# A change to a kernel

A Trainium2 kernel in raw Bass. Each change is traced through the code before it is run; then its result is given, and at the end why.

## The inputs

The reference program's inputs, by name, type and shape:

~~~text
x: float32 [10000, 512]
src: int32 [15000]
dst: int32 [15000]
L0_gnn_W_l: float32 [512, 512]
L0_gnn_W_r: float32 [512, 512]
L0_gnn_att: float32 [8, 64]
L0_gnn_bias: float32 [512]
L0_ffn_Wr: float32 [512, 8]
L0_ffn_br: float32 [8]
L0_ffn_W1: float32 [8, 512, 32]
L0_ffn_b1: float32 [8, 32]
L0_ffn_W2: float32 [8, 32, 512]
L0_ffn_b2: float32 [8, 512]
L1_gnn_W: float32 [512, 512]
L1_gnn_b: float32 [512]
L1_ffn_hash_proj: float32 [4, 512, 64]
L1_ffn_W1: float32 [64, 512, 32]
L1_ffn_W2: float32 [64, 32, 512]
~~~

## The kernel

This version passes the check below. Parts that the changes do not touch are left out, as marked.

~~~python
import numpy as np
from contextlib import ExitStack
import concourse.bass as bass
from concourse import mybir
from concourse.alu_op_type import AluOpType as ALU
ACT = mybir.ActivationFunctionType
F32 = mybir.dt.float32
BF16 = mybir.dt.bfloat16
I32 = mybir.dt.int32
U32 = mybir.dt.uint32
AX = mybir.AxisListType
P = 128
N, D = 10000, 512
E = 15000
H, C = 8, 64
DK = D // P
NT = -(-N // P)
NP = NT * P
TAIL = N - (NT - 1) * P
CE = C + 1
XE = H * CE
AW = XE + H
EP, EC = 120, E // 120
ET = -(-E // P)
EQ = -(-ET // 4)
FL = EP * P
# ... lines 27 to 32 stand in the diff
SLOTS = -(-CAP // P)
WR = 6
LISTED = (2 * N + ME * (P - 1)) // P
# ... lines 36 to 51 left out
def gnn_ffn(nc, x, xTt, src, dst, Wl, Wr, att, gbias, Wc0, b1c, W2e, b2e, WT, bG, hashp, M1, M2, out):
    ctx = ExitStack()
    with ctx:
        def sb(name, shape, dt=F32, on=None):
            return (on or ctx).enter_context(nc.sbuf_tensor(name, shape, dt))
        phase = []
        def sem(name):
            phase.append(nc.alloc_semaphore(name=name))
            return phase[-1]
# ... lines 61 to 65 left out
        def sems(name, n):
            return [sem(f"{name}{i}") for i in range(n)]
        psum = ctx.enter_context(nc.psum_tensor("psum", [P, 8, 512], F32))
        bank = [psum[:, i, :] for i in range(8)]
        pair = [psum[:, 4 + 2 * i:6 + 2 * i, 0:XE // 2] for i in range(2)]
# ... lines 71 to 73 left out
        EO = nc.dram_tensor("edge_sums0", [NONE + 16, AW], F32).ap()
        X2 = nc.dram_tensor("x2_rows", [NP, D], F32).ap()
        GR = nc.dram_tensor("gcn_rows", [NP, D], F32).ap()
        EO2 = nc.dram_tensor("edge_sums1", [NONE + 16, D], F32).ap()
# ... lines 78 to 80 left out
        ident = sb("ident", [P, P])
# ... lines 82 to 84 left out
        mhalf = sb("mhalf", [P, NT])
# ... lines 86 to 88 left out
        wc = sb("wc", [P, DK, FC + NE])
# ... lines 90 to 98 left out
        deg1 = sb("deg1", [P, NT])
        dis = sb("dis", [P, NT])
# ... lines 101 to 103 left out
        ones = sb("ones", [P, P])
        attc = sb("attc", [P, DK])
        attw = sb("attw", [P, 2, DK, 4 * H])
        mk = sb("mk", [P, P])
        mkn = sb("mkn", [P, P])
        mrow = sb("mrow", [P, 2], I32)
# ... lines 110 to 125 left out
        def heads(a, w=C):
            return a.rearrange("p (h c) -> p h c", h=H)[:, :, 0:w]
# ... lines 128 to 204 left out
        with nc.Block() as block:
            @block.sync
            def _(sp):
                def load(t):
                    s, n = t % 4, TAIL if t == NT - 1 else P
                    if t >= 4:
                        sp.wait_ge(a_mm, t - 3)
                    sp.dma_start(xT[:, s, :, :].rearrange("p k n -> p (k n)"), row(xTt, t)).then_inc(a_lt[s], 16)
                    if t >= 4:
                        sp.wait_ge(a_bn, t - 3)
                        sp.wait_ge(a_xb, t - 3)
                    sp.dma_start(xa[0:n, s, :], row(x, t, n)).then_inc(a_ld[s], 16)
                def store(t):
                    s = t % 4
                    sp.wait_ge(a_xl, t + 1)
                    sp.dma_start(row(XL, t), xl[:, s, :]).then_inc(a_st[s], 16)
                    sp.wait_ge(a_xr, t + 1)
                    sp.dma_start(row(XR, t), xr[:, s, :]).then_inc(a_sr[s], 16)
                    sp.wait_ge(a_xb, t + 1)
                    sp.dma_start(row(XX, t), xb[:, s, :]).then_inc(a_sb[s], 16)
                tiles_in_turn(NT, ((0, load), (4, store)))
                sp.wait_ge(w_rest, 9 * 16)
                sp.wait_ge(c_st, 48)
                for s in range(4):
                    sp.wait_ge(a_st[s], 16 * len(range(s, NT, 4)))
                    sp.wait_ge(a_sr[s], 16 * len(range(s, NT, 4)))
                    sp.wait_ge(a_sb[s], 16 * len(range(s, NT, 4)))
# ... lines 232 to 282 left out
            def _(pool):
# ... lines 284 to 317 left out
                def root(t):
# ... lines 319 to 325 left out
                    pool.tensor_tensor(rs[:, s, :], ve[:, s, :], mhalf[:, 0:1], ALU.pow).then_inc(a_rs, 1)
# ... lines 327 to 331 left out
                    pool.tensor_tensor(xsc[:, s, 0:1], minus1[:], nm[:, s, :], ALU.subtract)
                    pool.tensor_tensor(xsc[:, s, 1:2], rs[:, s, :], one[:], ALU.add).then_inc(a_sc, 1)
                def att_mul(t):
# ... lines 335 to 338 left out
                    if t >= 2:
# ... lines 340 to 351 stand in the diff
                nc.vector.tensor_copy(ef[:], ei[:]).then_inc(c_ef, 1)
# ... lines 353 to 356 left out
                def centre(w, b, n):
                    dve.wait_ge(a_cs, n)
                    nc.vector.scalar_tensor_tensor(w[:], bank[b].unsqueeze(1).to_broadcast([P, DK, D]), -1.0 / D, w[:],
# ... lines 360 to 487 left out
            def _(pe):
# ... lines 489 to 518 left out
                def tables(t):
                    if t == 7:
                        pe.wait_ge(c_dg, 1)
                        nc.tensor.matmul(bank[1][:, 0:EP], ones[0:EP, :], dgf[:], start=True, stop=True).then_inc(c_dgm, 1)
                        for a, rows in enumerate((win[:, 1, 0:P], win[:, 0, 0:P])):
                            last = nc.tensor.transpose(bank[6][:, a * EP:(a + 1) * EP], rows, ident[0:EP, 0:EP])
# ... lines 525 to 536 left out
        ml = sb("ml", [P, AW])
        mg = sb("mg", [P, AW])
# ... lines 539 to 544 left out
        mT = sb("mT", [P, 8, DK, P], F32, pb)
        mR = sb("mR", [P, 8, DK, P], F32, pb)
        pf = sb("pf", [P, 2, P], F32, pb)
        mx = sb("mx", [P, 2, P], F32, pb)
# ... lines 549 to 551 left out
        vv = sb("vv", [P, 8, XE], F32, pb)
# ... lines 553 to 566 stand in the diff
                        sp.wait_ge(b_S, u - 1)
                    sp.dma_start(md[:, h, :, :].rearrange("p j c -> p (j c)"),
                                 FD[4 * u * P:4 * (u + 1) * P].partition_broadcast(P)).then_inc(b_md[h], 16)
                    if u >= 2:
                        sp.wait_ge(b_mx, u - 1)
                    sp.dma_start(rst[:, h, :], bass.AP(RRR.tensor, 4 * u * 2 * P, [[2 * P, 4], [0, P // 4], [1, 2 * P]]))\
                        .then_inc(b_rs[h], 16)
                def store(u):
# ... lines 575 to 589 stand in the diff
                    if w >= 16:
                        pool.wait_ge(b_v, w - 15)
                    pool.indirect_dma_start(gl[:, w % 16, :], None, XL, bass.IndirectOffsetOnAxis(idx[:, 0, w:w + 1], 0),
                                            bounds_check=NP - 1, oob_is_err=False).then_inc(b_gl[w % 16], 16)
                    if w >= 8:
                        pool.wait_ge(b_m, w - 7)
                    pool.indirect_dma_start(gr[:, w % 8, :], None, XR, bass.IndirectOffsetOnAxis(idx[:, 1, w:w + 1], 0),
                                            bounds_check=NP - 1, oob_is_err=False).then_inc(b_gr[w % 8], 16)
            @block.vector
            def _(dve):
                nc.vector.memset(ml[:], 0.0).then_inc(b_0, 1)
                nc.vector.memset(mg[:], 0.0).then_inc(b_0, 1)
# ... lines 602 to 626 left out
                def same_run(u):
                    h = u % 2
                    dve.wait_ge(b_md[h], 16 * (u // 2 + 1))
                    if u >= 2:
                        dve.wait_ge(b_s, 4 * (u - 1))
                    nc.vector.tensor_tensor(sm[:, h, :, :], md[:, h, :, :],
                                            kd[:, 4 * u:4 * u + 4].unsqueeze(2).to_broadcast([P, 4, P]),
                                            ALU.is_equal).then_inc(b_S, 1)
                def weigh(w):
                    u, j = w // 4, w % 4
                    dve.wait_ge(b_wt, u + 1)
                    if w >= 8:
                        dve.wait_ge(b_s, w - 7)
                    nc.vector.tensor_tensor(heads(vv[:, w % 8, :], CE)[:, :, 0:C], heads(gl[:, w % 16, :]),
                                            wt[:, u % 2, j, :].unsqueeze(2).to_broadcast([P, H, C]),
# ... lines 642 to 647 stand in the diff
                        if k == 1 and mid is not None:
# ... lines 649 to 651 left out
                        for w in old[k:k + 1]:
                            weigh(w)
                        if k == 0 and mid is not None:
# ... lines 655 to 661 stand in the diff
                    pe.wait_ge(b_m, w + 1)
                    if w >= 2:
                        pe.wait_ge(b_mT, w - 1)
                    tr4(bank[w % 2], me[:, w % 4, :]).then_inc(b_t, 1)
                def logits(u):
                    pe.wait_ge(b_mT, quad(u)[-1] + 1)
                    if u >= 2:
                        pe.wait_ge(b_mo, u - 1)
                    for a, rows in enumerate((mT, mR)):
                        for k in range(DK):
                            for w in quad(u):
                                j = w % 4
                                last = nc.tensor.matmul(bank[2 + u % 2][32 * j:32 * j + 32, 0:P], attw[:, a, k, :],
# ... lines 675 to 677 left out
                def weights(u):
# ... lines 679 to 681 left out
                    nc.tensor.transpose(bank[2 + h][:, 2 * P:3 * P], mx[:, h, :], ident[:]).then_inc(b_et, 1)
                def sums(w):
                    u, j = w // 4, w % 4
                    pe.wait_ge(b_S, u + 1)
                    pe.wait_ge(b_v, w + 1)
                    pe.wait_ge(b_wo, u + 1)
                    if w >= 2:
                        pe.wait_ge(b_r, w - 1)
                    for a in range(2):
                        last = nc.tensor.matmul(pair[w % 2][:, a, :], sm[:, u % 2, j, :],
                                                vv[:, w % 8, a * XE // 2:(a + 1) * XE // 2], start=True, stop=True)
                    last.then_inc(b_s, 1)
                for u in range(EQ + 2):
# ... lines 695 to 700 stand in the diff
                        if k == 3 and mid is not None:
                            weights(mid)
                        for w in old[k:k + 1]:
                            sums(w)
            @block.scalar
            def _(act):
                def turned(w):
                    act.wait_ge(b_t, w + 1)
                    if w >= 8:
                        act.wait_ge(b_at, w // 4 - 1)
                    act.activation(mR[:, w % 8, :, :].rearrange("p k n -> p (k n)"), bank[w % 2], ACT.Relu)
                    act.activation(mT[:, w % 8, :, :].rearrange("p k n -> p (k n)"), bank[w % 2], ACT.Copy)\
                        .then_inc(b_mT, 1)
                def expo(u):
                    h = u % 2
                    act.wait_ge(b_d, u + 1)
                    if u >= 2:
                        act.wait_ge(b_et, u - 1)
                    act.activation(ea[:, h, :], dd[:, h, :], ACT.Exp).then_inc(b_e, 1)
                def of_heads(a):
                    return a.rearrange("p (j m) -> p j m", j=4)[:, :, 0:H]
                def largest(u):
                    h = u % 2
                    act.wait_ge(b_et, u + 1)
                    if u >= 2:
                        act.wait_ge(b_v, 4 * (u - 1))
                    act.activation(wt[:, h, :, :], of_heads(bank[2 + h][:, P:2 * P]), ACT.Copy).then_inc(b_wt, 1)
                    if u >= 2:
                        act.wait_ge(b_s, 4 * (u - 1))
                    act.activation(vv[:, 4 * h:4 * h + 4, :].rearrange("p j (h c) -> p j h c", h=H)[:, :, :, C],
# ... lines 731 to 736 stand in the diff
                    act.wait_ge(b_s, w + 1)
                    act.activation(eo[:, u % 2, j, 0:XE].rearrange("p (a c) -> p a c", a=2), pair[w % 2], ACT.Copy)\
                        .then_inc(b_r, 1)
                for u in range(EQ + 2):
                    ws, mid, old = quad(u), u - 1 if 1 <= u <= EQ else None, quad(u - 2)
                    for k in range(4):
                        for w in ws[k:k + 1]:
# ... lines 744 to 746 left out
                        for w in old[k:k + 1]:
# ... lines 748 to 847 stand in the diff
        li = sb("li", [P, 4, D], F32, pc)
        mxn = sb("mxn", [P, 4, H], F32, pc)
        df = sb("df", [P, 2, 4, H], F32, pc)
        fe = sb("fe", [P, 2, 2, 4, H], F32, pc)
        rd = sb("rd", [P, 4, H], F32, pc)
# ... lines 853 to 863 left out
        hb = sb("hb", [P, 2, FC + NE], F32, pc)
# ... lines 865 to 867 left out
        hm = sb("hm", [P, 2, FC + P], F32, pc)
        hT = sb("hT", [P, 2, FC // P, P], F32, pc)
        hTb = sb("hTb", [P, 2, P], BF16, pc)
# ... lines 871 to 876 stand in the diff
         c_tr1, c_x1T, c_up, c_hb, c_m8, c_i8, c_ix, c_oh, c_hm, c_trh, c_hT, c_dn, c_x2, c_nm2, c_sq2, c_ve2, c_rs2,
         c_sc, c_gs, c_b2) = (
            sem("c_" + n) for n in ("mn df f s den rd w ta ts o ex xq x1 nm sq ve rs tr1 x1T up hb m8 i8 ix oh hm "
                                    "trh hT dn x2 nm2 sq2 ve2 rs2 sc gs b2").split())
# ... lines 881 to 897 left out
        with nc.Block() as block:
            @block.sync
            def _(sp):
                def load(t):
                    s = t % 4
                    if t >= 4:
                        sp.wait_ge(c_xq, t - 3)
                    sp.dma_start(xx[:, s, :], row(XX, t)).then_inc(c_ld[s], 16)
                    if t >= 4:
                        sp.wait_ge(c_ts, t - 3)
                    sp.dma_start(li[:, s, :], row(XL, t)).then_inc(c_ll[s], 16)
                def store_x2(t):
                    sp.wait_ge(c_x2, t + 1)
                    sp.dma_start(row(X2, t), x2[:, t % 12, :]).then_inc(c_sx[t % 12], 16)
                def store_g(t):
                    sp.wait_ge(c_gs, t + 1)
                    sp.dma_start(row(GR, t), gs[:, t % 6, :]).then_inc(c_sg[t % 6], 16)
                tiles_in_turn(NT, ((0, load), (16, store_x2), (26, store_g)))
                for s in range(12):
                    sp.wait_ge(c_sx[s], 16 * len(range(s, NT, 12)))
                for s in range(6):
                    sp.wait_ge(c_sg[s], 16 * len(range(s, NT, 6)))
            @block.gpsimd
            def _(pool):
# ... lines 922 to 948 left out
                def minus_mean2(b):
                    n = slice(0, last4(b) - 4 * b)
# ... lines 951 to 955 left out
                def root2(b):
                    n = slice(0, last4(b) - 4 * b)
# ... lines 958 to 960 left out
                    pool.wait_ge(c_ve2, b + 1)
# ... lines 962 to 967 stand in the diff
                    if t + 9 < NT:
                        edge_rows(t + 9)
                tiles_in_turn(NT, ((3, average), (9, pairwise(root1)), (6, pairwise(minus_mean1)), (15, fourwise(minus_mean2)),
# ... lines 971 to 976 stand in the diff
                dve.wait_ge(c_b2, 2)
                nc.vector.tensor_copy(b2m[:], b2r[:]).then_inc(c_b2, 1)
                dve.wait_ge(c_b2, 3)
                nc.vector.tensor_copy(b2p[32:64, :], b2m[32:64, :]).then_inc(c_b2, 1)
# ... lines 981 to 986 stand in the diff
                    return slice(4 * b, last4(b)), slice(0, last4(b) - 4 * b)
                def larger(b):
                    own, n = group(b)
# ... lines 990 to 993 left out
                    nc.vector.tensor_tensor(mxn[:, n, :], ai[:, ring4(b), XE:AW][:, n, :], selfa[:, own, :], ALU.max)\
                        .then_inc(c_mn, 1)
                def below(b):
                    own, n = group(b)
# ... lines 998 to 1004 left out
                def edge_share(b):
                    own, n = group(b)
# ... lines 1007 to 1009 left out
                def weight_sum(b):
                    own, n = group(b)
# ... lines 1012 to 1103 left out
                def slopes(b):
                    own, n = slice(4 * b, last4(b)), slice(0, last4(b) - 4 * b)
# ... lines 1106 to 1114 left out
                def shifts_up(b):
                    own, n = slice(4 * b, last4(b)), slice(0, last4(b) - 4 * b)
                    dve.wait_ge(c_sc, 3 * b + 2)
                    nc.vector.tensor_tensor(sB[:, b % 5, 6, n], sB[:, b % 5, 6, n], dis[:, own], ALU.add).then_inc(c_sc, 1)
                tiles_in_turn(NT, (
                    (11, hidden), (5, negative), (0, once(larger, 0)), (21, fourwise(slopes)), (11, best), (2, listed_part),
                    (0, once(below, 0)), (21, fourwise(shifts)), (11, its_number), (2, self_part),
                    (0, once(edge_share, 1)), (21, fourwise(shifts_up)), (11, number_f), (4, positive),
                    (0, once(weight_sum, 1)), (11, one_hot), (0, once(inverse, 1)), (14, add_experts), (11, routed),
# ... lines 1124 to 1129 stand in the diff
                    if t >= 2:
                        pe.wait_ge(c_x1T, t - 1)
                    tr4(bank[4 * (t % 2)], x1[:, t % 10, :]).then_inc(c_tr1, 1)
                def up(t):
# ... lines 1134 to 1136 left out
                    mm4(bank[1 + 4 * (t % 2)][:, 0:FC + NE], x1T[:, t % 2, :, :], wc).then_inc(c_up, 1)
                def turn_h(t):
# ... lines 1139 to 1142 left out
                    tr4(bank[2 + 4 * h], hm[:, h, :], FC // P + 1).then_inc(c_trh, 1)
                def down(t):
# ... lines 1145 to 1148 left out
                    for k in range(FC // P):
                        nc.tensor.matmul(bank[3 + 4 * h], hT[:, h, k, :], w2[:, k, :], start=(k == 0), stop=False)
                    nc.tensor.matmul(bank[3 + 4 * h], hTb[:, h, :], b2p[:], start=False, stop=True).then_inc(c_dn, 1)
# ... lines 1152 to 1157 stand in the diff
                    if b >= 2:
                        act.wait_ge(c_ts, 4 * (b - 1))
                        act.wait_ge(c_ta, 4 * (b - 1))
                    act.activation(fe[:, b % 2, :, n, :], df[:, :, n, :], ACT.Exp).then_inc(c_f, 1)
# ... lines 1162 to 1164 left out
                def exp_of(t):
# ... lines 1166 to 1168 left out
                    act.activation(mi[:, t % 2, :], oc[:, t % 3, :], ACT.Exp).then_inc(c_ex, 1)
# ... lines 1170 to 1198 left out
                def scaled(t):
# ... lines 1200 to 1202 left out
                    act.activation(gs[:, t % 6, :], x2[:, t % 12, :], ACT.Identity, scale=sum2(t, 5),
# ... lines 1204 to 1207 left out
        pd = ExitStack()
        nl = sb("nl", [P, D])
        ng = sb("ng", [P, D])
# ... lines 1211 to 1217 stand in the diff
            @block.sync
            def _(sp):
# ... lines 1220 to 1231 stand in the diff
                    if w >= 8:
                        pool.wait_ge(d_s, w - 7)
                    pool.indirect_dma_start(gg[:, w % 8, :], None, GR, bass.IndirectOffsetOnAxis(idx[:, 0, w:w + 1], 0),
                                            bounds_check=NP - 1, oob_is_err=False).then_inc(d_ld[w % 8], 16)
            @block.vector
            def _(dve):
                nc.vector.memset(nl[:], 0.0).then_inc(d_0, 1)
                nc.vector.memset(ng[:], 0.0).then_inc(d_0, 1)
                for u in range(EQ):
                    if u == 4:
                        dve.wait_ge(d_hs, 1)
                        nc.vector.scalar_tensor_tensor(hp[:], bank[7][:, 0:MH * ME].unsqueeze(1).to_broadcast([P, DK, MH * ME]),
                                                       -1.0 / D, hp[:], ALU.mult, ALU.add).then_inc(d_wc, 1)
                    if u == 6:
                        dve.wait_ge(d_ws, 1)
                        nc.vector.scalar_tensor_tensor(wg[:], bank[6].unsqueeze(1).to_broadcast([P, DK, D]), -1.0 / D, wg[:],
                                                       ALU.mult, ALU.add).then_inc(d_wc, 1)
                    dve.wait_ge(d_md, u + 1)
                    if u >= 2:
                        dve.wait_ge(d_s, 4 * (u - 1))
# ... lines 1252 to 1258 stand in the diff
                def heads_of(u):
                    if u >= 2:
                        pe.wait_ge(d_S, u - 1)
                    for j in range(4):
                        w = 4 * u + j
                        last = nc.tensor.matmul(bank[4 + u % 2][:, j * P:(j + 1) * P],
                                                ident[0:EP, w:w + 1].to_broadcast([EP, P]), win[:, 0, 0:P],
                                                start=True, stop=True)
                    last.then_inc(d_md, 1)
                heads_of(0)
                for w in range(ET):
# ... lines 1270 to 1276 left out
                    if w == 8:
                        for k in range(DK):
                            last = nc.tensor.matmul(bank[7][:, 0:MH * ME], ones[:], hp[:, k, :], start=(k == 0),
                                                    stop=(k == DK - 1))
                        last.then_inc(d_hs, 1)
                    if w == 14:
                        for k in range(DK):
                            last = nc.tensor.matmul(bank[6], ones[:], wg[:, k, :], start=(k == 0), stop=(k == DK - 1))
                        last.then_inc(d_ws, 1)
# ... lines 1286 to 1288 left out
            def _(act):
                for w in range(ET):
# ... lines 1291 to 1322 stand in the diff
        IDX = nc.dram_tensor("slot_tokens", [(ME * SLOTS + LISTED), P], I32).ap()
# ... lines 1324 to 1367 left out
        cc = sb("cc", [P, ME], F32, pe_)
# ... lines 1369 to 1374 left out
        tab = sb("tab", [P, 4], F32, pe_)
# ... lines 1376 to 1381 stand in the diff
            sems("e_" + n, k) for n, k in (("ld", 4), ("lx", 8), ("le", 8), ("s3", 8), ("sn", 4), ("id", 1)))
        (e_co, e_lo, e_0, e_y, e_try, e_yT, e_g, e_z, e_r, e_x3, e_nm, e_sq, e_ve, e_rs, e_n3, e_tr, e_nT, e_lg, e_lc, e_m8, e_i8,
         e_cd, e_ab, e_ti, e_at, e_rk, e_pk, e_sl, e_oh, e_vm, e_os, e_cu, e_pre, e_jk, e_pl, e_tw, e_p2, e_k1,
         e_k2, e_w, e_i, e_is, e_sk, e_tot, e_w1) = (
            sem("e_" + n) for n in ("co lo 0 y try yT g z r x3 nm sq ve rs n3 tr nT lg lc m8 i8 cd ab ti at rk pk sl oh vm os "
                                    "cu pre jk pl tw p2 k1 k2 w i is sk tot w1").split())
# ... lines 1388 to 1403 left out
        with nc.Block() as block:
# ... lines 1405 to 1439 left out
            def _(pool):
# ... lines 1441 to 1451 left out
                def edge_rows(t):
# ... lines 1453 to 1455 left out
                    pool.indirect_dma_start(ea2[:, t % 8, :], None, EO2, bass.IndirectOffsetOnAxis(nodeq[:, t:t + 1], 0),
                                            bounds_check=NONE, oob_is_err=False).then_inc(e_le[t % 8], 16)
                def enter(t):
                    pool.wait_ge(e_w, t // 4 + 1)
                    pool.wait_ge(e_is, 16)
                    for k in range(2):
                        pool.indirect_dma_start(IDXF, bass.IndirectOffsetOnAxis(sl3[:, k, t:t + 1], 0),
                                                sl3[:, 2, t:t + 1], None, bounds_check=ME * SLOTS * P - 1,
                                                oob_is_err=False).then_inc(e_id[0], 16)
# ... lines 1465 to 1470 left out
                def root(t):
# ... lines 1472 to 1476 left out
                        pool.wait_ge(e_n3, t - 3)
# ... lines 1478 to 1483 stand in the diff
                pool.memset(idr[:], 0).then_inc(e_lo, 1)
# ... lines 1485 to 1492 left out
                for c in range(2):
                    pool.indirect_dma_start(idr[:, c, :], None, IDX, bass.IndirectOffsetOnAxis(tid[:, c:c + 1], 0),
                                            bounds_check=ME * SLOTS + LISTED - 1, oob_is_err=False)\
                        .then_inc(g_ld, 16)
# ... lines 1497 to 1502 stand in the diff
                def both(t):
# ... lines 1504 to 1679 left out
                for c in range(2):
# ... lines 1681 to 1685 left out
                    then(nc.vector.tensor_tensor(tt[:, c, 2:3], ntl[:, c:c + 1], tt[:, c, 1:2], ALU.subtract))
# ... lines 1687 to 1695 left out
                nc.vector.tensor_copy(ids[:], bank[1][:, 0:2 * P]).then_inc(g_rw, 1)
# ... lines 1697 to 1702 stand in the diff
                        pe.wait_ge(e_yT, t)
# ... lines 1704 to 1821 left out
            def _(sp):
                sp.wait_ge(z_0, 1)
                sp.dma_start(YL[LISTED * P:LISTED * P + P, :], zrow[:]).then_inc(z_st, 16)
                for g in range(EARLY, NG):
                    if g >= WR:
                        sp.wait_ge(p_dn, tiles(g - WR)[-1] + 1)
                    for t in tiles(g):
                        down_weights(sp, t)
            @block.gpsimd
            def _(pool):
                pool.memset(zrow[:], 0.0).then_inc(z_0, 1)
                for t in range(LISTED):
                    if t < 8:
                        pool.wait_ge(p_clear, t + 1)
                    if t >= 8:
                        pool.wait_ge(p_tr, t - 7)
                    pool.indirect_dma_start(xg[:, t % 8, :], None, XN3, bass.IndirectOffsetOnAxis(ids[:, t:t + 1], 0),
                                            bounds_check=NP - 1, oob_is_err=False).then_inc(p_ld[t % 8], 16)
# ... lines 1840 to 1971 left out
            def _(sp):
                def load(b):
                    if b >= 3:
                        sp.wait_ge(q_st[b % 3], 16 * (b // 3))
                    n = len(members(b))
                    sp.dma_start(qx[:, b % 3, 0:n, :], X3[4 * b * P:(4 * b + n) * P, :].rearrange("(t p) c -> p t c", p=P))\
                        .then_inc(q_x[b % 3], 16)
                def store(b):
                    sp.wait_ge(q_b, members(b)[-1] + 1)
                    n = sum(1 for t in members(b) if t < NT - 1)
                    if n < len(members(b)):
                        sp.dma_start(out[(NT - 1) * P:N, :], qx[0:TAIL, b % 3, n, :]).then_inc(q_st[b % 3], 16)
                    sp.dma_start(out[4 * b * P:(4 * b + n) * P, :].rearrange("(t p) c -> p t c", p=P),
                                 qx[:, b % 3, 0:n, :]).then_inc(q_st[b % 3], 16)
                for b in range(NG4 + 1):
                    if b < NG4:
                        load(b)
                    if b >= 1:
                        store(b - 1)
                for k in range(3):
                    sp.wait_ge(q_st[k], 16 * (len(range(k, NG4, 3)) + ((NG4 - 1) % 3 == k)))
            @block.gpsimd
            def _(pool):
                for b in range(NG4):
                    if b >= 3:
                        pool.wait_ge(q_ix, b - 2)
                        pool.wait_ge(q_b, members(b - 3)[-1] + 1)
                    for t in members(b):
                        for k in range(2):
                            pool.indirect_dma_start(q0[:, b % 3, t % 4, k, :], None, YL,
                                                    bass.IndirectOffsetOnAxis(qs[:, b % 3, t % 4, k:k + 1], 0),
                                                    bounds_check=LISTED * P, oob_is_err=False)\
                                .then_inc(q_ld[b % 3], 16)
# ... lines 2005 to 2075 left out
~~~

## The check

Each version is built for the chip and then run in the instruction-level simulator with its race detector on. The run must end, and the outputs must be finite and agree with the reference within bounds. A version can fail by a data race, a semaphore race, a deadlock, NaN or inf, wrong values, a read of memory that it has not written, or a refusal by the build. The simulator fills memory that was never written with NaN and refuses most reads of bytes that still belong to an earlier tile.

## Change 1, to the kernel above

~~~diff
--- before.py
+++ after.py
@@ -27,6 +27,7 @@
 NONE = ET * P
 NE, FH = 8, 32
 FC = NE * FH
+HC = (FC + NE) // 2
 ME, MH, MF = 64, 4, 32
 MC = ME * MF
 CAP = 4 * N * 2 // ME
@@ -340,12 +341,13 @@
                         pool.wait_ge(a_al, t - 1)
                     pool.tensor_tensor(la[:, h, :], mm[:, h, :], att_b[:], ALU.mult).then_inc(a_la, 1)
                 def degrees(t):
-                    if t == NT - 1:
+                    if t >= NT - 5:
+                        piece = slice(16 * (t - NT + 5), min(16 * (t - NT + 6), NT))
                         pool.wait_ge(h_deg, 2)
-                        pool.tensor_tensor(dis[:], deg1[:], mhalf[:], ALU.pow).then_inc(a_dis, 1)
+                        pool.tensor_tensor(dis[:, piece], deg1[:, piece], mhalf[:, piece], ALU.pow).then_inc(a_dis, 1)
                 tiles_in_turn(NT, ((0, root), (3, att_mul), (0, degrees)))
                 pool.wait_ge(a_sc, NT)
-                pool.wait_ge(a_dis, 1)
+                pool.wait_ge(a_dis, 5)
             @block.vector
             def _(dve):
                 dve.wait_ge(c_int, 32)
@@ -553,14 +555,15 @@
         wt = sb("wt", [P, 2, 4, H], F32, pb)
         eo = sb("eo", [P, 2, 4, AW], F32, pb)
         b_gl, b_gr = sems("b_gl", 16), sems("b_gr", 8)
-        b_md, b_rs, b_st = sems("b_md", 2), sems("b_rs", 2), sems("b_st", 2)
-        (b_m, b_t, b_mT, b_at, b_pf, b_mx, b_d, b_e, b_et, b_wt, b_wo, b_mo, b_S, b_v, b_s, b_r, b_0) = (
-            sem("b_" + n) for n in "m t mT at pf mx d e et wt wo mo S v s r 0".split())
+        b_md, b_rs, b_st, b_bd = sems("b_md", 2), sems("b_rs", 2), sems("b_st", 2), sems("b_bd", 2)
+        (b_m, b_t, b_mT, b_at, b_pf, b_mx, b_d, b_e, b_et, b_wt, b_wo, b_mo, b_S, b_v, b_s, b_r, b_0, b_ws, b_wc) = (
+            sem("b_" + n) for n in "m t mT at pf mx d e et wt wo mo S v s r 0 ws wc".split())
         def quad(u):
             return range(4 * u, min(4 * u + 4, ET)) if 0 <= u < EQ else ()
         with nc.Block() as block:
             @block.sync
             def _(sp):
+                sp.wait_ge(b_0, 2)
                 def tables(u):
                     h = u % 2
                     if u >= 2:
@@ -575,15 +578,21 @@
                     ws = quad(u)
                     sp.wait_ge(b_r, ws[-1] + 1)
                     sp.wait_ge(b_mo, u + 1)
+                    for w in ws:
+                        sp.dma_start(ml[w:w + 1, :], eo[P - 1:P, u % 2, w % 4, :]).then_inc(b_bd[u % 2], 16)
+                        sp.dma_start(mg[w:w + 1, :], eo[0:1, u % 2, w % 4, :]).then_inc(b_bd[u % 2], 16)
                     sp.dma_start(EO[ws[0] * P:(ws[-1] + 1) * P, :].rearrange("(j p) c -> p j c", p=P),
                                  eo[:, u % 2, 0:len(ws), :]).then_inc(b_st[u % 2], 16)
                 for u in range(EQ + 2):
+                    if u < 2:
+                        sp.wait_ge(b_gr[4 * u + 3], 16)
                     if u < EQ:
                         tables(u)
                     if u >= 2:
                         store(u - 2)
                 for k in range(2):
                     sp.wait_ge(b_st[k], 16 * len(range(k, EQ, 2)))
+                    sp.wait_ge(b_bd[k], 32 * sum(len(quad(u)) for u in range(k, EQ, 2)))
             @block.gpsimd
             def _(pool):
                 for w in range(ET):
@@ -642,6 +651,13 @@
                                             ALU.mult).then_inc(b_v, 1)
                 for u in range(EQ + 2):
                     ws, mid, old = quad(u), u - 1 if 1 <= u <= EQ else None, quad(u - 2)
+                    if u == 9:
+                        dve.wait_ge(b_ws, 1)
+                        for a in range(2):
+                            own = slice(a * HC, (a + 1) * HC)
+                            sums_of = bank[4 + a][:, XE // 2:XE // 2 + HC]
+                            nc.vector.scalar_tensor_tensor(wc[:, :, own], sums_of.unsqueeze(1).to_broadcast([P, DK, HC]),
+                                                           -1.0 / D, wc[:, :, own], ALU.mult, ALU.add).then_inc(b_wc, 1)
                     for k in range(4):
                         for w in ws[k:k + 1]:
                             both(w)
@@ -655,7 +671,7 @@
                             same_run(mid)
                         if k == 1 and mid is not None:
                             maxima(mid)
-                dve.wait_ge(b_0, 2)
+                dve.wait_ge(b_wc, 2)
             @block.tensor
             def _(pe):
                 def turn(w):
@@ -695,6 +711,13 @@
                     ws, mid, old = quad(u), u - 1 if 1 <= u <= EQ else None, quad(u - 2)
                     if mid is not None:
                         logits(mid)
+                    if u == 8:
+                        pe.wait_ge(b_r, old[0])
+                        for a in range(2):
+                            for k in range(DK):
+                                last = nc.tensor.matmul(bank[4 + a][:, XE // 2:XE // 2 + HC], ones[:],
+                                                        wc[:, k, a * HC:(a + 1) * HC], start=(k == 0), stop=(k == DK - 1))
+                        last.then_inc(b_ws, 1)
                     for k in range(4):
                         for w in ws[k:k + 1]:
                             turn(w)
@@ -731,6 +754,7 @@
                                    of_heads(bank[2 + h][:, P:2 * P]), ACT.Copy).then_inc(b_wo, 1)
                     if u >= 2:
                         act.wait_ge(b_st[h], 16 * (u // 2))
+                        act.wait_ge(b_bd[h], 128 * (u // 2))
                     act.activation(eo[:, h, :, XE:AW], of_heads(bank[2 + h][:, 2 * P:3 * P]), ACT.Copy).then_inc(b_mo, 1)
                 def results(w):
                     u, j = w // 4, w % 4
@@ -748,100 +772,6 @@
                             results(w)
                     if mid is not None:
                         largest(mid)
-        pm = ExitStack()
-        mdg = sb("mdg", [P, H, P], F32, pm)
-        mxm = sb("mxm", [P, H, P], F32, pm)
-        mgt = sb("mgt", [P, H, P], F32, pm)
-        mmx = sb("mmx", [P, 2, H], F32, pm)
-        mfo = sb("mfo", [P, H], F32, pm)
-        (m_cs, m_cc, m_ld, m_dg, m_x, m_ad, m_c, m_e, m_t, m_ev, m_s, m_f, m_st) = (
-            sem("m_" + n) for n in "cs cc ld dg x ad c e t ev s f st".split())
-        with nc.Block() as block:
-            @block.gpsimd
-            def _(pool):
-                for k in range(2):
-                    pool.wait_ge(b_st[k], 16 * len(range(k, EQ, 2)))
-                pool.indirect_dma_start(ml[:], None, EO, bass.IndirectOffsetOnAxis(mrow[:, 1:2], 0),
-                                        bounds_check=ET * P - 1, oob_is_err=False).then_inc(m_ld, 16)
-                pool.indirect_dma_start(mg[:], None, EO, bass.IndirectOffsetOnAxis(mrow[:, 0:1], 0),
-                                        bounds_check=ET * P - 1, oob_is_err=False).then_inc(m_ld, 16)
-                pool.wait_ge(m_f, 3)
-                pool.indirect_dma_start(EO, bass.IndirectOffsetOnAxis(mrow[:, 0:1], 0), mg[:], None,
-                                        bounds_check=ET * P - 1, oob_is_err=False).then_inc(m_st, 16)
-                pool.wait_ge(m_st, 16)
-            @block.vector
-            def _(dve):
-                dve.wait_ge(m_cs, 1)
-                nc.vector.scalar_tensor_tensor(wc[:], bank[7][:, 0:FC + NE].unsqueeze(1).to_broadcast([P, DK, FC + NE]),
-                                               -1.0 / D, wc[:], ALU.mult, ALU.add).then_inc(m_cc, 1)
-                dve.wait_ge(m_cc, 1)
-                dve.wait_ge(m_ld, 32)
-                for a in range(2):
-                    own = slice(4 * a, 4 * a + 4)
-                    nc.vector.tensor_tensor(mdg[:, own, :], ident[:].unsqueeze(1).to_broadcast([P, 4, P]),
-                                            ml[:, XE + 4 * a:XE + 4 * a + 4].unsqueeze(2).to_broadcast([P, 4, P]), ALU.mult)\
-                        .then_inc(m_dg, 1)
-                for a in range(2):
-                    dve.wait_ge(m_x, a + 1)
-                    nc.vector.tensor_tensor(mxm[:, 4 * a:4 * a + 4, :], bank[a].rearrange("p (h v) -> p h v", h=4),
-                                            mkn[:].unsqueeze(1).to_broadcast([P, 4, P]), ALU.add).then_inc(m_ad, 1)
-                for a in range(2):
-                    dve.wait_ge(m_ad, a + 1)
-                    nc.vector.tensor_reduce(mmx[:, 0, 4 * a:4 * a + 4], mxm[:, 4 * a:4 * a + 4, :], AX.X, ALU.max)\
-                        .then_inc(m_c, 1)
-                dve.wait_ge(m_c, 2)
-                nc.vector.tensor_tensor(mmx[:, 1, :], mmx[:, 0, :], mg[:, XE:AW], ALU.max).then_inc(m_c, 1)
-                dve.wait_ge(m_c, 3)
-                for a in range(2):
-                    own = slice(4 * a, 4 * a + 4)
-                    nc.vector.tensor_tensor(mxm[:, own, :], mxm[:, own, :],
-                                            mmx[:, 1, own].unsqueeze(2).to_broadcast([P, 4, P]), ALU.subtract).then_inc(m_c, 1)
-                nc.vector.tensor_tensor(mfo[:], mg[:, XE:AW], mmx[:, 1, :], ALU.subtract).then_inc(m_c, 1)
-                dve.wait_ge(m_e, 3)
-                nc.vector.tensor_tensor(heads(mg[:, 0:XE], CE), heads(mg[:, 0:XE], CE),
-                                        mfo[:].unsqueeze(2).to_broadcast([P, H, CE]), ALU.mult).then_inc(m_f, 1)
-                dve.wait_ge(m_c, 6)
-                nc.vector.tensor_copy(mg[:, XE:AW], mmx[:, 1, :]).then_inc(m_f, 1)
-                dve.wait_ge(m_f, 2)
-                dve.wait_ge(m_s, 1)
-                nc.vector.tensor_tensor(mg[:, 0:XE].rearrange("p (a c) -> p a c", a=2),
-                                        mg[:, 0:XE].rearrange("p (a c) -> p a c", a=2), pair[0], ALU.add)\
-                    .then_inc(m_f, 1)
-            @block.tensor
-            def _(pe):
-                pe.wait_ge(b_r, ET)
-                pe.wait_ge(b_mo, EQ)
-                for k in range(DK):
-                    last = nc.tensor.matmul(bank[7][:, 0:FC + NE], ones[:], wc[:, k, :], start=(k == 0), stop=(k == DK - 1))
-                last.then_inc(m_cs, 1)
-                for a in range(2):
-                    pe.wait_ge(m_dg, a + 1)
-                    nc.tensor.matmul(bank[a], ones[:], mdg[:, 4 * a:4 * a + 4, :].rearrange("p h v -> p (h v)"),
-                                     start=True, stop=True).then_inc(m_x, 1)
-                for a in range(2):
-                    pe.wait_ge(m_e, a + 1)
-                    for h in range(4):
-                        last = nc.tensor.transpose(bank[2 + a][:, h * P:(h + 1) * P], mxm[:, 4 * a + h, :], ident[:])
-                    last.then_inc(m_t, 1)
-                for a in range(2):
-                    pe.wait_ge(m_ev, a + 1)
-                    for h in range(4 * a, 4 * a + 4):
-                        last = nc.tensor.matmul(pair[0][:, a, h % 4 * CE:(h % 4 + 1) * CE], mgt[:, h, :],
-                                                ml[:, h * CE:(h + 1) * CE], start=True, stop=True)
-                last.then_inc(m_s, 1)
-            @block.scalar
-            def _(act):
-                for a in range(2):
-                    act.wait_ge(m_c, 4 + a)
-                    act.activation(mxm[:, 4 * a:4 * a + 4, :].rearrange("p h v -> p (h v)"),
-                                   mxm[:, 4 * a:4 * a + 4, :].rearrange("p h v -> p (h v)"), ACT.Exp).then_inc(m_e, 1)
-                act.wait_ge(m_c, 6)
-                act.activation(mfo[:], mfo[:], ACT.Exp).then_inc(m_e, 1)
-                for a in range(2):
-                    act.wait_ge(m_t, a + 1)
-                    act.activation(mgt[:, 4 * a:4 * a + 4, :].rearrange("p h v -> p (h v)"), bank[2 + a], ACT.Copy)\
-                        .then_inc(m_ev, 1)
-        pm.close()
         end_phase(pb)
         pc = ExitStack()
         ai = sb("ai", [P, 12, AW], F32, pc)
@@ -871,6 +801,11 @@
         b2r = sb("b2r", [P, D], F32, pc)
         b2m = sb("b2m", [P, D], BF16, pc)
         x2 = sb("x2", [P, 12, D], F32, pc)
+        mxm = x2[:, 0:2, :].rearrange("p a (h v) -> p (a h) v", v=P)
+        mgt = x2[:, 2:4, :].rearrange("p a (h v) -> p (a h) v", v=P)
+        mmx = x2[:, 4, 0:2 * H].rearrange("p (a h) -> p a h", a=2)
+        mfo = x2[:, 5, 0:H]
+        m_x, m_ad, m_c, m_e, m_t, m_ev, m_s, m_f, m_st = (sem("m_" + n) for n in "x ad c e t ev s f st".split())
         gs = sb("gs", [P, 6, D], F32, pc)
         c_ld, c_ll, c_le, c_sx, c_sg = (sems("c_" + n, k) for n, k in (("ld", 4), ("ll", 4), ("le", 12), ("sx", 12), ("sg", 6)))
         (c_mn, c_df, c_f, c_s, c_den, c_rd, c_w, c_ta, c_ts, c_o, c_ex, c_xq, c_x1, c_nm, c_sq, c_ve, c_rs,
@@ -962,6 +897,10 @@
                     if b >= 5:
                         pool.wait_ge(c_sc, 3 * (b - 4))
                     pool.tensor_tensor(sB[:, b % 5, 4, n], sB[:, b % 5, 3, n], mhalf[:, n], ALU.pow).then_inc(c_rs2, 1)
+                pool.wait_ge(m_f, 3)
+                pool.indirect_dma_start(EO, bass.IndirectOffsetOnAxis(mrow[:, 0:1], 0), mg[:], None,
+                                        bounds_check=ET * P - 1, oob_is_err=False).then_inc(m_st, 16)
+                pool.wait_ge(m_st, 16)
                 for t in range(9):
                     edge_rows(t)
                 def later_rows(t):
@@ -971,6 +910,27 @@
                                     (20, fourwise(root2)), (1, later_rows)))
             @block.vector
             def _(dve):
+                for a in range(2):
+                    dve.wait_ge(m_x, a + 1)
+                    nc.vector.tensor_tensor(mxm[:, 4 * a:4 * a + 4, :], bank[a].rearrange("p (h v) -> p h v", h=4),
+                                            mkn[:].unsqueeze(1).to_broadcast([P, 4, P]), ALU.add).then_inc(m_ad, 1)
+                for a in range(2):
+                    dve.wait_ge(m_ad, a + 1)
+                    nc.vector.tensor_reduce(mmx[:, 0, 4 * a:4 * a + 4], mxm[:, 4 * a:4 * a + 4, :], AX.X, ALU.max)\
+                        .then_inc(m_c, 1)
+                dve.wait_ge(m_c, 2)
+                nc.vector.tensor_tensor(mmx[:, 1, :], mmx[:, 0, :], mg[:, XE:AW], ALU.max).then_inc(m_c, 1)
+                dve.wait_ge(m_c, 3)
+                for a in range(2):
+                    own = slice(4 * a, 4 * a + 4)
+                    nc.vector.tensor_tensor(mxm[:, own, :], mxm[:, own, :],
+                                            mmx[:, 1, own].unsqueeze(2).to_broadcast([P, 4, P]), ALU.subtract).then_inc(m_c, 1)
+                nc.vector.tensor_tensor(mfo[:], mg[:, XE:AW], mmx[:, 1, :], ALU.subtract).then_inc(m_c, 1)
+                dve.wait_ge(m_e, 3)
+                nc.vector.tensor_tensor(heads(mg[:, 0:XE], CE), heads(mg[:, 0:XE], CE),
+                                        mfo[:].unsqueeze(2).to_broadcast([P, H, CE]), ALU.mult).then_inc(m_f, 1)
+                dve.wait_ge(m_c, 6)
+                nc.vector.tensor_copy(mg[:, XE:AW], mmx[:, 1, :]).then_inc(m_f, 1)
                 nc.vector.tensor_copy(b2p[:], b2[:]).then_inc(c_b2, 1)
                 dve.wait_ge(c_b2, 1)
                 nc.vector.tensor_tensor(b2r[:], b2[:], b2p[:], ALU.subtract).then_inc(c_b2, 1)
@@ -981,6 +941,11 @@
                 nc.vector.tensor_tensor(b2r[64:96, :], b2r[64:96, :], b2m[64:96, :], ALU.subtract).then_inc(c_b2, 1)
                 dve.wait_ge(c_b2, 5)
                 nc.vector.tensor_copy(b2p[64:96, :], b2r[64:96, :]).then_inc(c_b2, 1)
+                dve.wait_ge(m_f, 2)
+                dve.wait_ge(m_s, 1)
+                nc.vector.tensor_tensor(mg[:, 0:XE].rearrange("p (a c) -> p a c", a=2),
+                                        mg[:, 0:XE].rearrange("p (a c) -> p a c", a=2), pair[0], ALU.add)\
+                    .then_inc(m_f, 1)
                 def ring4(b):
                     return slice(4 * (b % 3), 4 * (b % 3) + 4)
                 def group(b):
@@ -1124,6 +1089,23 @@
                     (0, once(shares, 1))))
             @block.tensor
             def _(pe):
+                for a in range(2):
+                    for h in range(4):
+                        last = nc.tensor.matmul(bank[a][:, h * P:(h + 1) * P],
+                                                ml[:, XE + 4 * a + h:XE + 4 * a + h + 1].to_broadcast([P, P]), ident[:],
+                                                start=True, stop=True)
+                    last.then_inc(m_x, 1)
+                for a in range(2):
+                    pe.wait_ge(m_e, a + 1)
+                    for h in range(4):
+                        last = nc.tensor.transpose(bank[2 + a][:, h * P:(h + 1) * P], mxm[:, 4 * a + h, :], ident[:])
+                    last.then_inc(m_t, 1)
+                for a in range(2):
+                    pe.wait_ge(m_ev, a + 1)
+                    for h in range(4 * a, 4 * a + 4):
+                        last = nc.tensor.matmul(pair[0][:, a, h % 4 * CE:(h % 4 + 1) * CE], mgt[:, h, :],
+                                                ml[:, h * CE:(h + 1) * CE], start=True, stop=True)
+                last.then_inc(m_s, 1)
                 pe.wait_ge(c_b2, 6)
                 def turn1(t):
                     pe.wait_ge(c_x1, t + 1)
@@ -1152,6 +1134,16 @@
                 tiles_in_turn(NT, ((8, turn1), (9, up), (12, turn_h), (13, down)))
             @block.scalar
             def _(act):
+                for a in range(2):
+                    act.wait_ge(m_c, 4 + a)
+                    act.activation(mxm[:, 4 * a:4 * a + 4, :].rearrange("p h v -> p (h v)"),
+                                   mxm[:, 4 * a:4 * a + 4, :].rearrange("p h v -> p (h v)"), ACT.Exp).then_inc(m_e, 1)
+                act.wait_ge(m_c, 6)
+                act.activation(mfo[:], mfo[:], ACT.Exp).then_inc(m_e, 1)
+                for a in range(2):
+                    act.wait_ge(m_t, a + 1)
+                    act.activation(mgt[:, 4 * a:4 * a + 4, :].rearrange("p h v -> p (h v)"), bank[2 + a], ACT.Copy)\
+                        .then_inc(m_ev, 1)
                 def exp_shift(b):
                     n = slice(0, last4(b) - 4 * b)
                     act.wait_ge(c_df, 2 * b + 2)
@@ -1211,7 +1203,7 @@
         gg = sb("gg", [P, 8, D], F32, pd)
         sm2 = sb("sm2", [P, 2, 4, P], F32, pd)
         go = sb("go", [P, 3, 4, D], F32, pd)
-        d_ld, d_st = sems("d_ld", 8), sems("d_st", 3)
+        d_ld, d_st, d_bd = sems("d_ld", 8), sems("d_st", 3), sems("d_bd", 3)
         d_md, d_S, d_s, d_out, d_ws, d_hs, d_wc, d_0 = (
             sem("d_" + n) for n in ("md", "S", "s", "out", "ws", "hs", "wc", "0"))
         with nc.Block() as block:
@@ -1220,12 +1212,17 @@
                 def store(u):
                     ws = quad(u)
                     sp.wait_ge(d_out, ws[-1] + 1)
+                    for w in ws:
+                        sp.dma_start(nl[w:w + 1, :], go[P - 1:P, u % 3, w % 4, :]).then_inc(d_bd[u % 3], 16)
+                        sp.dma_start(ng[w:w + 1, :], go[0:1, u % 3, w % 4, :]).then_inc(d_bd[u % 3], 16)
                     sp.dma_start(EO2[ws[0] * P:(ws[-1] + 1) * P, :].rearrange("(j p) c -> p j c", p=P),
                                  go[:, u % 3, 0:len(ws), :]).then_inc(d_st[u % 3], 16)
+                sp.wait_ge(d_0, 2)
                 for u in range(EQ):
                     store(u)
                 for k in range(3):
                     sp.wait_ge(d_st[k], 16 * len(range(k, EQ, 3)))
+                    sp.wait_ge(d_bd[k], 32 * sum(len(quad(u)) for u in range(k, EQ, 3)))
             @block.gpsimd
             def _(pool):
                 for w in range(ET):
@@ -1252,7 +1249,6 @@
                     nc.vector.tensor_tensor(sm2[:, u % 2, :, :], bank[4 + u % 2].rearrange("p (j c) -> p j c", j=4),
                                             kd[:, 4 * u:4 * u + 4].unsqueeze(2).to_broadcast([P, 4, P]),
                                             ALU.is_equal).then_inc(d_S, 1)
-                dve.wait_ge(d_0, 2)
                 dve.wait_ge(d_wc, 2)
             @block.tensor
             def _(pe):
@@ -1291,32 +1287,9 @@
                     u, j = w // 4, w % 4
                     if j == 0 and u >= 3:
                         act.wait_ge(d_st[u % 3], 16 * (u // 3))
+                        act.wait_ge(d_bd[u % 3], 128 * (u // 3))
                     act.wait_ge(d_s, w + 1)
                     act.activation(go[:, u % 3, j, :], bank[j], ACT.Copy).then_inc(d_out, 1)
-        n_ld, n_s, n_f, n_st = (sem("n_" + n) for n in "ld s f st".split())
-        with nc.Block() as block:
-            @block.gpsimd
-            def _(pool):
-                for k in range(3):
-                    pool.wait_ge(d_st[k], 16 * len(range(k, EQ, 3)))
-                pool.indirect_dma_start(nl[:], None, EO2, bass.IndirectOffsetOnAxis(mrow[:, 1:2], 0),
-                                        bounds_check=ET * P - 1, oob_is_err=False).then_inc(n_ld, 16)
-                pool.indirect_dma_start(ng[:], None, EO2, bass.IndirectOffsetOnAxis(mrow[:, 0:1], 0),
-                                        bounds_check=ET * P - 1, oob_is_err=False).then_inc(n_ld, 16)
-                pool.wait_ge(n_f, 1)
-                pool.indirect_dma_start(EO2, bass.IndirectOffsetOnAxis(mrow[:, 0:1], 0), ng[:], None,
-                                        bounds_check=ET * P - 1, oob_is_err=False).then_inc(n_st, 16)
-                pool.wait_ge(n_st, 16)
-            @block.vector
-            def _(dve):
-                dve.wait_ge(n_ld, 32)
-                dve.wait_ge(n_s, 1)
-                nc.vector.tensor_tensor(ng[:], bank[0], ng[:], ALU.add).then_inc(n_f, 1)
-            @block.tensor
-            def _(pe):
-                pe.wait_ge(d_out, ET)
-                pe.wait_ge(n_ld, 32)
-                nc.tensor.matmul(bank[0], mk[:], nl[:], start=True, stop=True).then_inc(n_s, 1)
         end_phase(pd)
         X3 = nc.dram_tensor("x3_rows", [NP, D], F32).ap()
         XN3 = nc.dram_tensor("n3_rows", [NP, D], F32).ap()
@@ -1376,6 +1349,7 @@
         tid = sb("tid", [P, 2], I32, pe_)
         idr = sb("idr", [P, 2, P], I32, pe_)
         idf = sb("idf", [P, 2, P], F32, pe_)
+        n_s, n_f, n_st = (sem("n_" + n) for n in "s f st".split())
         g_c = sem("g_c")
         g_ld, g_t, g_tr, g_rw, g_rw2 = (sem(n) for n in ("g_ld", "g_t", "g_tr", "g_rw", "g_rw2"))
         e_ld, e_lx, e_le, e_s3, e_sn, e_id = (
@@ -1478,6 +1452,10 @@
                     pool.tensor_tensor(sE[:, s, 4:5], sE[:, s, 3:4], mhalf[:, 0:1], ALU.pow).then_inc(e_rs, 1)
                     pool.wait_ge(e_rs, 2 * t + 1)
                     pool.tensor_tensor(sE[:, s, 5:6], sE[:, s, 4:5], sE[:, s, 1:2], ALU.mult).then_inc(e_rs, 1)
+                pool.wait_ge(n_f, 1)
+                pool.indirect_dma_start(EO2, bass.IndirectOffsetOnAxis(mrow[:, 0:1], 0), ng[:], None,
+                                        bounds_check=ET * P - 1, oob_is_err=False).then_inc(n_st, 16)
+                pool.wait_ge(n_st, 16)
                 for t in range(4):
                     edge_rows(t)
                 pool.memset(skipi[:], int(SKIP)).then_inc(e_sk, 1)
@@ -1497,6 +1475,8 @@
             @block.vector
             def _(dve):
                 nc.vector.memset(cum[:, 0, 0, :], 0.0).then_inc(e_0, 1)
+                dve.wait_ge(n_s, 1)
+                nc.vector.tensor_tensor(ng[:], bank[0], ng[:], ALU.add).then_inc(n_f, 1)
                 dve.wait_ge(e_0, 1)
                 dve.wait_ge(e_lo, 2)
                 dve.wait_ge(e_i, 4)
@@ -1697,6 +1677,7 @@
                 dve.wait_ge(g_rw, 2)
             @block.tensor
             def _(pe):
+                nc.tensor.matmul(bank[0], mk[:], nl[:], start=True, stop=True).then_inc(n_s, 1)
                 def turn_y(t):
                     pe.wait_ge(e_y, t + 1)
                     if t >= 1:
~~~

### Trace

1. Hunks in order.
- `HC = (FC + NE) // 2` = 132.
- `degrees`: one pow on `dis` becomes five column pieces; `a_dis` ends at 5.
- Phase b semaphores: adds `b_bd` (2), `b_ws`, `b_wc`.
- Phase b sync: waits `b_0`, then `b_gr[3]` and `b_gr[7]`; `store` copies edge rows of `eo` into `ml`, `mg`.
- Vector, tensor: `wc` is centred in phase b through columns 260:392 of banks 4 and 5.
- Scalar: waits `b_bd` before reusing `eo`.
- The `pm` block is removed; its merge moves to the head of phase c, with scratch as views of `x2`.
- Phase d: rows of `go` go to `nl`, `ng` under `d_bd`; the `n_` block is removed and its work moves to phase e.

2. `degrees`: N = 10000 gives NT = 79. At t = 74 the piece is 0:16, at t = 76 it is 32:48, at t = 78 it is 64:79. The five pieces cover all 79 columns once, matching `a_dis` 5. Each needs `h_deg` 2, now at t = 74 instead of 78. The producer of `h_deg` is left out, so whether it depends on late pool tiles is not visible.

3. Row copies: E = 15000 gives ET = 118, EQ = 30; quad(29) is 116, 117. Does a DMA into `ml[w:w+1]` race with `memset(ml)`? Sync waits `b_0` 2, after both memsets. Are source bytes complete? `b_r` ≥ ws[-1]+1 covers columns 0:520, and `b_mo` ≥ u+1 covers 520:528. Rows 118 to 127 keep zero. Source and destination are both [1, 528], and SBUF to SBUF by DMA is allowed.

4. Count of `b_bd`: a full quad adds 8 × 16 = 128. At u = 2 scalar waits 128 (quad 0); at u = 28, 14 × 128 = 1792 (quads 0 to 26, even); at u = 29, 14 × 128 for odd quads 1 to 27. Quad 28 cannot issue before scalar raises `b_mo` to 29, so a wait meets the full total only. The Trainium skill warns that two DMAs in flight on one semaphore make partial counts meaningless; here every wait is for the sum of all issued. Final totals: 32 × 60 = 1920 and 32 × 58 = 1856, agreeing with 15 quads and 14 quads plus two tiles. `results` overwrites `eo` columns 0:520 only after `largest(u)` in the scalar program, so the same waits cover it.

5. Can the `b_gr` waits hang? Gathers 0 to 7 have no printed wait that depends on tables: `w >= 8` and `w >= 16` guard the others. `b_gr[3]` reaches 16 from w = 3; w = 11 is issued only after `b_m` 4, so its increments cannot stand in for the first. It closes.

6. `wc` sums. At u = 8 `old[0]` is 24, so tensor waits `b_r` 24: `results(23)` is done, and all sums issued so far are 0 to 23. No scalar read of banks 4, 5 is open. Columns 260 + 132 = 392 ≤ 512. Four matmuls accumulate back to back per bank, so no other `start=True` comes between. Later `sums` clear the bits of the bank, not data, and write columns 0:260 with `start=True, stop=True`, so the sums survive. `b_ws` sits on the last matmul; matmuls complete in order.

7. Does the vector read at `u == 9` meet another engine in bank 4 or 5? After the sums, tensor issues `sums(24)` and `sums(26)` to pair[0], and scalar reads them in `results(24)`, `results(26)`. The vector waits only `b_ws`. `sums(28)` needs `b_v` 29, that is `weigh(28)`, which follows the centring in vector order, so it is safe. `sums(26)` needs `b_v` 27, given in u = 8, before; nothing printed makes the vector wait for its end. `both` and part of the mid work are left out, but the ring of `me` points only to `b_t`.

8. How close can they come? `sums(26)` is ready once `turn(34)` and `weigh(26)` are done. Vector then still has `both(35)` and `weigh(27)`, each over 512 or so columns, before u = 9. `sums(26)` is two matmuls of 260 columns and `results(26)` a 520-column copy; they tend to finish in that interval. The bytes are disjoint: 0:260 against 260:392, so no value can be wrong by order. Under the skill's PSUM page, a collision needs two engines in one bank and quadrant at the same time, so the danger is timing, kept open as the main doubt. A checker that demands a happens-before per bank would object.

9. `wc` write-back: slices 0:132 and 132:264 are written after tensor has read all of `wc`. Vector waits `b_wc` 2 before the block ends; phase c reads `wc` later. One PSUM input per instruction is legal.

10. Merge in phase c. Tensor's first matmul gives out[m, n] = ml[n, col], since the stationary operand is a column broadcast and the moving one is the identity; this equals the old ones-times-diagonal. Column ranges h·128 fill bank 0 and then bank 1. `ml` landed under the `b_bd` final waits. Vector waits `m_x` 1, 2; scalar waits `m_c` 4, 5, 6; tensor waits `m_e`, then `m_ev`; vector waits `m_e` 3, then `m_s`. No cycle: pool waits only `m_f` 3, and the `c_b2` steps in between wait only on the vector.

11. Are the `x2` views overwritten early? Slots 0 to 5 hold `mxm`, `mgt`, `mmx`, `mfo`: 2 × 512 = 8 × 128. Tile 0's `x2` needs the expert path after `turn1`, which needs `x1` from edge rows; `edge_rows` follows `m_st` 16, which follows `m_f` 3, `m_s` and all scratch reads. Banks 0 to 5 are reused only by that same chain. It closes.

12. The removed block's waits on `b_st` are still made by sync at the end of phase b, so the EO scatter comes after the stores. Vector's old `b_0` wait is replaced by sync's.

13. Phase d: `d_bd` at u = 3 is 128, at u = 29 it is 9 × 128 for quads 2 to 26. Memsets are ordered by `d_0` 2, and sync waits the final totals. `go` reuse waits at j = 0, and later j follow on scalar.

14. Phase e: `mk` × `nl` into bank 0, `n_s`, vector add, `n_f`, pool scatter, `n_st`, then `edge_rows`. Vector waits `n_s` before `e_lo`, and pool waits `n_f` before its `e_lo` memset: no cycle. Tensor's next printed use waits `e_y`. Whether that comes from edge rows is left out, but a GCN sum would need them.

15. Weighing: counts, slots and the merge chain all close. The riskiest access is the centring read of banks 4 and 5 beside `sums(26)`. What speaks for it is the disjoint columns and `sums(28)` held behind `b_v`; what remains open is a same-time bank collision, fault B. The forecast is a pass with that doubt.

Verdict before the run: it passes the check (chance of passing: 60 in 100).

### Result

The version failed with a data race.

~~~text
PsumBankConflict: PSUM bank conflict (core 0): DVE READ(psum) and the earlier PE WRITE(psum) both use PSUM bank 4, partitions 0-31, and nothing orders them: the earlier instruction is PE instruction #1355 and engine DVE is only synchronized with PE instructions through #1350.
Prior Instruction I-8678 :  PE Matmult wait:S[b_r]>=23 out=[dt.float32@psum_set+2048:[[4096, 128], [1, 260]]] in=[dt.float32@vv_set:[[4160, 128], [1, 260]], dt.float32@sm_set:[[1024, 128], [1, 128]]] start_tensor_calc=True stop_tensor_calc=True tile_size=(128, 128) tile_position=(0, 0) 
Current Instruction I-7169 : DVE TensorScalarPtr wait:S[b_ws]>=1 out=[dt.float32@wc_set:[[1056, 128], [264, 4], [1, 132]]] in=[dt.float32@psum_set+2308:[[4096, 128], [0, 4], [1, 132]], -0.001953125, dt.float32@wc_set:[[1056, 128], [264, 4], [1, 132]]] op0=AluOpType.mult reverse0=False op1=AluOpType.add reverse1=False apply_transpose=False is_tensor_scalar_addr=False is_scalar_tensor_tensor=True is_tensor_tensor_scan=False negate_second_output=False  update:S[b_wc]++1
~~~

## Trying a fix

Steps 7 and 8 found it, for `sums(26)`; the message names `sums(24)`, whose `b_r` wait is 23, in bank 4. `b_ws` precedes both. At `u == 9` the vector must also wait `b_r` 27, covering their writes and scalar reads; `sums(28)` is already held by `b_v`.

~~~diff
--- before.py
+++ after.py
@@ -654,4 +654,5 @@
                     if u == 9:
                         dve.wait_ge(b_ws, 1)
+                        dve.wait_ge(b_r, quad(u - 3)[-1])
                         for a in range(2):
                             own = slice(a * HC, (a + 1) * HC)
~~~

`quad(6)[-1]` is 27, so `results(24)` and `results(26)` have ended, and through their `b_s` waits so have both sums. The next writer, `sums(28)`, needs `weigh(28)`, behind the centring. The risk is a cycle: `results(26)` needs vector work up to `u == 8`, likely including the left-out mid lines, never `u == 9`. Faults in the moved merges could still show, but their printed chains close. Chance of passing: 83 in 100.

The patched version passed the check.

The run confirms that `b_r` 27 closes the fault and that no second one shows; the patched version was not run on a chip. The patch cures it: the vector's `u == 9` work now starts after `results(26)`, which gives up that overlap and no part of the change. "for `sums(26)`" is too narrow: step 7 lists `sums(24)` too. The forecast's "likely" about the mid lines was a guess at left-out code.

## Why change 1 failed

The Trainium skill's PSUM page has accesses by different engines guarded by bank and quadrant, not by address, so disjoint columns order nothing. Before the change, the `wc` sums waited for `b_r` ET and `b_mo` EQ and used bank 7, when no `sums` of the loop was left to follow. On a chip the page gives `PSUM_COLLISION` and mostly wrong read data if the accesses overlap; whether they would is not run.

The trace in hindsight. Step 8 went wrong, and step 15 followed it. Step 7 found that "The vector waits only `b_ws`" and listed `sums(24)` and `sums(26)` on the same banks. Step 8 then let timing answer: they "tend to finish in that interval". That assumed the vector's remaining work outlasts the tensor engine's, which no printed wait enforces, and it weighed only `sums(26)`, though `sums(24)` is equally unordered. It also called `sums(26)` ready "once `turn(34)` and `weigh(26)` are done", but `pe.wait_ge(b_r, w - 1)` holds it for `b_r` 25 as well, that is, for `results(24)`.

Step 8 also wrote that a checker demanding happens-before per bank "would object", yet the check as described runs a race detector. The latest printed `b_s` thresholds before `u == 9`, 24 in `same_run(7)` and 20 in `weigh(27)`, would have shown the missing edge; the patched version supplies it with `b_r` 27.

The recounted totals of steps 4 and 13 (1792, 1920, 1856, and 9 × 128) hold.

To carry over. When a side computation is put into spare columns of a PSUM bank that a running pipeline uses, check that semaphores order its reader against every access that another engine makes to the same bank and quadrant, reads included, not only against its own matmul. Disjoint columns and likely timing order nothing.
